# A change to a kernel

A Trainium2 kernel in Tile for eight cores. Each change is traced through the code before it is run; then its result is given, and at the end why.

## The reference

~~~python
import numpy as np
import jax
import jax.numpy as jnp
def _softmax(x, axis=-1):
    return jax.nn.softmax(x, axis=axis)
def _gelu(x):
    return jax.nn.gelu(x, approximate=True)
def _silu(x):
    return jax.nn.silu(x)
def _sigmoid(x):
    return jax.nn.sigmoid(x)
def _layernorm(x, axis=-1, eps=1e-05):
    m = jnp.mean(x, axis=axis, keepdims=True)
    v = jnp.var(x, axis=axis, keepdims=True)
    return (x - m) / jnp.sqrt(v + eps)
def _scatter_add(tgt, idx, src, axis=0):
    return tgt.at[idx].add(src)
def _segment_sum(src, seg, n):
    return jax.ops.segment_sum(src, seg, n)
kernel_name = 'mk_seq_postln_d1_jaxref_r4_a902ff'
def setup_float32(seed: int=0):
    np.random.seed(seed)
    _w = jnp.asarray
    def _L0_attn_setup():
        import jax, jax.numpy as jnp
        import numpy as np
        DIM = 256
        N_HEADS = 16
        HEAD_DIM = DIM // N_HEADS
        SCALE = HEAD_DIM ** (-0.5)
        key = jax.random.key(0)
        k1, k2, k3 = jax.random.split(key, 3)
        x = jax.random.normal(k1, (4, 512, DIM), dtype=jnp.float32)
        w_qkv = jax.random.normal(k2, (DIM, 3 * DIM), dtype=jnp.float32) * DIM ** (-0.5)
        w_proj = jax.random.normal(k3, (DIM, DIM), dtype=jnp.float32) * DIM ** (-0.5)
        b_proj = jnp.zeros((DIM,), dtype=jnp.float32)
        return {'x': x, 'w_qkv': w_qkv, 'w_proj': w_proj, 'b_proj': b_proj}
    _L0_attn_in = _L0_attn_setup()
    def _L0_ffn_setup():
        import jax, jax.numpy as jnp
        import numpy as np
        B, C, D = (2, 512, 256)
        I = 512
        E, K = (8, 2)
        CF = 1.25
        key = jax.random.key(0)
        k1, k2, k3, k4 = jax.random.split(key, 4)
        scale = 0.02
        return {'hidden_states': jax.random.normal(k1, (B, C, D), jnp.float32), 'Wg': jax.random.normal(k2, (E, D), jnp.float32) * scale, 'W1': jax.random.normal(k3, (E, D, 2 * I), jnp.float32) * scale, 'W2': jax.random.normal(k4, (E, I, D), jnp.float32) * scale}
    _L0_ffn_in = _L0_ffn_setup()
    _d = {'L0_attn_x': _L0_attn_in['x'], 'L0_attn_w_qkv': _L0_attn_in['w_qkv'], 'L0_attn_w_proj': _L0_attn_in['w_proj'], 'L0_attn_b_proj': _L0_attn_in['b_proj'], 'L0_ffn_Wg': _L0_ffn_in['Wg'], 'L0_ffn_W1': _L0_ffn_in['W1'], 'L0_ffn_W2': _L0_ffn_in['W2']}
    _x0 = _d['L0_attn_x']
    _d['L0_attn_x'] = jax.random.normal(jax.random.fold_in(jax.random.key(0), 1), (32, 512, 256), dtype=_x0.dtype)
    del _x0
    return _d
def reference_float32(L0_attn_x, L0_attn_w_qkv, L0_attn_w_proj, L0_attn_b_proj, L0_ffn_Wg, L0_ffn_W1, L0_ffn_W2):
    def _L0_attn_ref(x, w_qkv, w_proj, b_proj):
        import jax, jax.numpy as jnp
        import numpy as np
        DIM = 256
        N_HEADS = 16
        HEAD_DIM = DIM // N_HEADS
        SCALE = HEAD_DIM ** (-0.5)
        b, s, d = x.shape
        qkv = (x @ w_qkv).reshape(b, s, 3, N_HEADS, HEAD_DIM)
        q, k, v = jnp.moveaxis(qkv, 2, 0)
        scores = jnp.einsum('bqhd,bkhd->bhqk', q, k) * SCALE
        attn = jax.nn.softmax(scores, axis=-1)
        out = jnp.einsum('bhqk,bkhd->bqhd', attn, v).reshape(b, s, d)
        return out @ w_proj + b_proj
    def _L0_ffn_ref(hidden_states, Wg, W1, W2):
        import jax, jax.numpy as jnp
        import numpy as np
        B, C, D = (2, 512, 256)
        I = 512
        E, K = (8, 2)
        CF = 1.25
        Bx, Cx, d = hidden_states.shape
        N = Bx * Cx
        cap = int(N * K * CF / E)
        x = hidden_states.reshape(N, d)
        logits = x @ Wg.T
        top_v, top_i = jax.lax.top_k(logits, K)
        gates = jax.nn.softmax(top_v, axis=-1)
        flat_e = top_i.reshape(N * K)
        gates_f = gates.reshape(N * K)
        tok = jnp.repeat(jnp.arange(N), K)
        onehot = jax.nn.one_hot(flat_e, E, dtype=jnp.int32)
        pos = jnp.cumsum(onehot, axis=0) - 1
        pos_f = jnp.take_along_axis(pos, flat_e[:, None], axis=1)[:, 0]
        keep = pos_f < cap
        pos_safe = jnp.where(keep, pos_f, cap)
        exp_batches = jnp.zeros((E, cap, d), x.dtype).at[flat_e, pos_safe].set(x[tok], mode='drop')
        h = jnp.einsum('ecd,edf->ecf', exp_batches, W1)
        inp, gate = jnp.split(h, 2, axis=-1)
        h = jax.nn.gelu(inp, approximate=False) * gate
        exp_out = jnp.einsum('eci,eid->ecd', h, W2)
        gathered = exp_out[flat_e, jnp.minimum(pos_safe, cap - 1)]
        contrib = jnp.where(keep, gates_f, 0.0)[:, None] * gathered
        out = jax.ops.segment_sum(contrib, tok, num_segments=N)
        return out.reshape(Bx, Cx, d)
    x = L0_attn_x
    x = _layernorm(x + _L0_attn_ref(x, L0_attn_w_qkv, L0_attn_w_proj, L0_attn_b_proj), axis=-1)
    x = _layernorm(x + _L0_ffn_ref(x, L0_ffn_Wg, L0_ffn_W1, L0_ffn_W2), axis=-1)
    return x
_drawn_inputs = setup_float32
def setup_float32(seed=0):
    import zlib
    import numpy as np
    out = dict(_drawn_inputs(seed))
    spreads = {'L0_attn_b_proj': (0.0, 0.1)}
    factors = {'L0_ffn_Wg': 3.652, 'L0_ffn_W1': 3.188, 'L0_ffn_W2': 3.181}
    for name, (base, spread) in spreads.items():
        noise = np.random.default_rng([zlib.crc32(name.encode()), seed]).standard_normal(out[name].shape)
        drawn = base * np.exp(spread * noise) if base else spread * noise
        out[name] = jnp.asarray(drawn.astype(out[name].dtype))
    for name, factor in factors.items():
        out[name] = (out[name] * factor).astype(out[name].dtype)
    return out
def setup_inputs():
    return {k: jnp.asarray(v).astype(jnp.bfloat16) for k, v in setup_float32(0).items()}
def reference(**inputs):
    out = reference_float32(**{k: v.astype(jnp.float32) for k, v in inputs.items()})
    return jax.tree.map(lambda v: v.astype(jnp.bfloat16), out)
~~~

## The kernel

This version passes the check below. Parts that the changes do not touch are left out, as marked.

~~~python
from concourse import mybir, bass
from concourse.bass import IndirectOffsetOnAxis
from concourse.ap import dram_disjoint_views
from concourse.libnrt import PhysicalAddress
from concourse.replica_groups import get_dma_mask_from_physical, logical_to_physical_core_id
BF = mybir.dt.bfloat16
F32 = mybir.dt.float32
I32 = mybir.dt.int32
U32 = mybir.dt.uint32
AF = mybir.ActivationFunctionType
ALU = mybir.AluOpType
AX = mybir.AxisListType
ET = mybir.EngineType
EPS = 1e-5
NB = 4
NT = 16
NU = 2
UOF = [0, 0, 0, 1]
UB0 = [UOF.index(u) for u in range(NU)]
UBL = [NB - 1 - UOF[::-1].index(u) for u in range(NU)]
UT0 = [4 * b for b in UB0]
UT = [4 * UOF.count(u) for u in range(NU)]
R = 128 * max(UT)
R1 = R + 128
NJ = [2 * n + 7 for n in UT]
NJM = max(NJ)
TRASH = 256 * max(UT)
W = 260
CAP = 5120
DEN_LO = 1e-24
DEN_HI = 1e33
HP = 400
SYNC = mybir.DependencyInfo(mybir.DependencyClass.Sync, mybir.DependencyReason.DATA)
NOSYNC = mybir.DependencyInfo(mybir.DependencyClass.NoSync, mybir.DependencyReason.DATA)
WHY = "the value is clamped or a count where it is made"
def input_shard_spec():
    return {"L0_attn_x": (("core_a", "core_b", "hbm"), None, None)}
def kernel(tc, ins, outs):
# ... lines 39 to 42 left out
    bp_d = ins["L0_attn_b_proj"]
    wg_d = ins["L0_ffn_Wg"]
# ... lines 45 to 48 left out
    st = ExitStack()
    cp = st.enter_context(tc.sbuf_pool(name="const", bufs=1))
    ps = st.enter_context(tc.tile_pool(name="ps", bufs=1, space=bass.MemoryType.PSUM))
    dr = st.enter_context(tc.tile_pool(name="dr", bufs=1, space=bass.MemoryType.DRAM))
    def pm(shape, dt=F32):
        return ps.tile(shape, dt, tag="m", bufs=3, name="m")
    V, G, S, P = nc.vector, nc.gpsimd, nc.scalar, nc.tensor
    def rsqrt(out_, var, n, pool):
        hv = pool.tile([128, n], F32, name="hv", bufs=2)
        V.tensor_scalar(hv[:], var, EPS, None, op0=ALU.add)
        sh = pool.tile([128, n], I32, name="sh", bufs=2)
        V.tensor_scalar(sh[:], hv[:].bitcast(I32), 1, None, op0=ALU.arith_shift_right)
        V.tensor_scalar(hv[:], hv[:], -0.5, None, op0=ALU.mult)
        y = pool.tile([128, n], F32, name="yn", bufs=2)
        V.tensor_scalar(y[:].bitcast(I32), sh[:], -1.0, 1597463007.0, op0=ALU.mult, op1=ALU.add)
        yield
        for i in range(3):
            t = pool.tile([128, n], F32, name="tn", bufs=2)
# ... lines 67 to 70 left out
    ident = cp.tile([128, 128], BF, name="ident")
    G.memset(ident[:], 0.0)
    G.affine_select(out=ident[:], in_=ident[:], compare_op=ALU.not_equal, fill=1.0, base=0,
                    pattern=[[-1, 128]], channel_multiplier=1)
    x_sb = [cp.tile([128, 4, 256], BF, name=f"x_sb{b}") for b in range(NB)]
    def load_x(b):
        nc.sync.dma_start(out=x_sb[b][:], in_=x_d[b].rearrange("(t p) d -> p t d", p=128))
    load_x(0)
    wq_raw = cp.tile([128, 2, 768], BF, name="wq_raw")
    nc.scalar.dma_start(out=wq_raw[:], in_=wqkv_d.rearrange("(c p) f -> p c f", p=128))
    for b in range(1, NB):
        load_x(b)
    wp_pad = cp.tile([128, 4, 264], BF, name="wp_pad")
    G.memset(wp_pad[:], 0.0)
    wp_v = wp_d.rearrange("(m q a p r) d -> p q r m a d", m=2, q=2, a=2, p=2)
    wg_raw = cp.tile([8, 256], BF, name="wg_raw")
    brow = cp.tile([1, 8], BF, name="brow")
    bias = cp.tile([128, 256], BF, name="bias")
    bT = cp.tile([128, 2], BF, name="bT")
    for j in range(4):
        for m in range(2):
            nc.scalar.dma_start(out=wp_pad[32 * j:32 * j + 16, 2 * m:2 * m + 2, 0:256], in_=wp_v[j // 2][j % 2][:, m])
    nc.scalar.dma_start(out=wg_raw[:], in_=wg_d[:, :])
    nc.scalar.dma_start(out=bias[:], in_=bp_d[:].unsqueeze(0).to_broadcast([128, 256]))
    nc.scalar.dma_start(out=bT[:], in_=bp_d.rearrange("(c p) -> p c", p=128))
    hrow = cp.tile([128, 4], F32, name="hrow")
    for a in range(4):
        V.tensor_reduce(hrow[:, a:a + 1], ident[:].rearrange("p (j a r) -> p j a r", a=4, r=16)[:, :, a, :],
                        axis=AX.XY, op=ALU.add)
    v_aug = [cp.tile([128, 4, 16, 32], BF, name=f"v_aug{b}") for b in range(2)]
    for b in range(2):
        G.memset(v_aug[b][:], 1.0)
    upper = cp.tile([128, 128], BF, name="upper")
# ... lines 104 to 106 left out
    ones = cp.tile([128, 128], BF, name="ones")
    V.memset(ones[:], 1.0)
    it = cp.tile([128, 8], I32, name="it")
    G.iota(it[:], pattern=[[-1, 8]], base=8, channel_multiplier=0)
    w8 = cp.tile([128, 8], F32, name="w8")
    V.tensor_copy(w8[:], it[:])
    i8 = cp.tile([128, 8], F32, name="i8")
    V.tensor_scalar(i8[:], w8[:], -1.0, 8.0, op0=ALU.mult, op1=ALU.add)
    er = cp.tile([128, 8], F32, name="er")
    V.tensor_scalar(er[:], i8[:], float(R1), None, op0=ALU.mult)
    negh = cp.tile([128, 4], F32, name="negh")
    V.memset(negh[:], -0.5)
    itj = cp.tile([128, NJM], I32, name="itj")
    G.iota(itj[:], pattern=[[1, NJM]], base=0, channel_multiplier=0)
    jt = cp.tile([128, NJM], F32, name="jt")
    V.tensor_copy(jt[:], itj[:])
    itr = cp.tile([128, 8, 8], I32, name="itr")
    G.iota(itr[:], pattern=[[1, 8], [-1, 8]], base=0, channel_multiplier=0)
    tri = cp.tile([128, 8, 8], F32, name="tri")
    V.tensor_scalar(tri[:], itr[:], 0.0, None, op0=ALU.is_gt)
    reset = cp.tile([128, 8, 5], F32, name="reset")
    V.memset(reset[:], 1.0)
    V.memset(reset[:, :, 0:1], 0.0)
    zero = cp.tile([128, 15, W], BF, name="zero")
    V.memset(zero[:], 0.0)
    V.tensor_scalar(zero[:, :, 257], jt[:, 0:15], 16.0, float(TRASH), op0=ALU.mult, op1=ALU.add)
    xf = cp.tile([128, NT, W // 2], F32, name="xf")
    x1 = xf[:].bitcast(BF)
    itt = cp.tile([128, NT], I32, name="itt")
# ... lines 136 to 138 left out
    mv = cp.tile([128, NT, 2], F32, name="mv")
    rstd = cp.tile([128, NT], F32, name="rstd")
    lraw = cp.tile([128, NT, 8], F32, name="lraw")
    den = cp.tile([128, 8, 32], F32, name="den")
    oh = [cp.tile([128, NT, 8], F32, name=f"oh{k}") for k in range(2)]
    slot = cp.tile([128, NT, 8], F32, name="slot")
    tidx = cp.tile([128, NT, 8], U32, name="tidx")
    tval = cp.tile([128, NT, 8], F32, name="tval")
    gt = [cp.tile([128, NT], F32, name=f"gt{k}") for k in range(2)]
    cum = [cp.tile([128, 8, 5], F32, name=f"cum{b}") for b in range(NB)]
    cnt = [c[:, :, 4] for c in cum]
    wreg = [cp.tile([1, NJ[u]], I32, name=f"wreg{u}") for u in range(NU)]
    rreg = [cp.tile([1, NJ[u]], I32, name=f"rreg{u}") for u in range(NU)]
    ej = [cp.tile([128, NJ[u]], F32, name=f"ej{u}") for u in range(NU)]
    wall = cp.tile([128, 8, 3072], BF, name="wall")
    wallf = wall[:].rearrange("p e f -> p (e f)")
    xs_d = [dr.tile([8 * R1 + 7 * 128, W], BF, name=f"xs_d{u}") for u in range(NU)]
    yt_d = [dr.tile([TRASH + 16 * 15, 256], BF, name=f"yt_d{u}") for u in range(NU)]
# ... lines 157 to 159 left out
    wgT = cp.tile([128, 2, 8], BF, name="wgT")
    swg = cp.tile([128, 8], F32, name="swg")
    def setup_proj():
# ... lines 163 to 167 left out
        for g in range(4):
# ... lines 169 to 171 left out
            wpT = ap.tile([128, 2, 128], BF, name="wpT", bufs=2)
# ... lines 173 to 178 left out
        yield 500
        t = pm([1, 8])
        for c in range(2):
            P.matmul(t[:], lhsT=bT[:, c:c + 1], rhs=wgT[:, c, :], start=c == 0, stop=c == 1)
        V.tensor_copy(brow[:], t[:])
        t = pm([128, 8])
        for c in range(2):
            P.matmul(t[:], lhsT=ones[:], rhs=wgT[:, c, :], start=c == 0, stop=c == 1)
        V.tensor_scalar(swg[:], t[:], -1.0, None, op0=ALU.mult)
        yield 200
    def clear_xs(u, tag):
        er_ = rp.tile([1, 8], I32, name="crow", bufs=1)
        V.tensor_copy(er_[:], cnt[UBL[u]][0:1])
        yield
        rr = nc.values_load_multi_w_load_instructions(er_[:], engines=[ET.SP], min_val=0, max_val=8 * R1 - 128,
                                                      skip_runtime_bounds_check_because=WHY)[1]
        for e, r in enumerate(rr):
            i = nc.sync.dma_start(out=xviews[u][e][bass.ds(r, 128), :], in_=zero[:, e, :])
            tc.declare_no_dep(i.ins, group=f"scatter{u}{tag}", reason="no assignment has a slot there")
    def weights():
        for e in range(8):
            for c in range(2):
                yield wall[:, e, 1024 * c:1024 * c + 1024], w1_d[e][128 * c:128 * c + 128, :]
            yield wall[:, e, 2048:3072].rearrange("p (c d) -> p c d", c=4), w2_d[e].rearrange("(c p) d -> p c d", p=128)
    weight_pieces = list(weights())
    def load_weights(n=1):
        for dst, src in [weight_pieces.pop(0) for _ in range(min(n, len(weight_pieces)))]:
            i = G.dma_start(out=dst, in_=src)
            if "qk" in T:
                tc.add_manual_dep(i.ins, T["qk"].ins.name, SYNC, reason="small transfers stay quick")
    T = {"guard": False}
    def few(n, g):
        return g if T["guard"] else n
    def prep_items(b):
        def xt():
            xT = ap.tile([128, 2, 512], BF, name="xT", bufs=few(3, 1))
            T["xT", b] = xT
            for c in range(2):
                t = pm([128, 512], BF)
                for k in range(4):
                    P.transpose(t[:, 128 * k:128 * k + 128], x_sb[b][:, k, 128 * c:128 * c + 128], ident[:])
                (S.copy if b == 0 and c else V.tensor_copy)(xT[:, c, :], t[:])
                yield 512
        def v(k):
            xT = T["xT", b]
            t = pm([128, 2, 256])
            for s in range(2):
                for c in range(2):
                    P.matmul(t[:, s, :], lhsT=xT[:, c, 128 * (k + s):128 * (k + s) + 128], rhs=wq_raw[:, c, 512:768],
                             start=c == 0, stop=c == 1)
                    yield 256
            V.tensor_copy(v_aug[b % 2][:, k:k + 2, :, 0:16], t[:].rearrange("p s (h r) -> p s h r", r=16))
        def q(m):
            if m == 0:
                T["q", b] = ap.tile([128, 2, 512], BF, name="q", bufs=2)
            t = pm([128, 512])
            for c in range(2):
                P.matmul(t[:], lhsT=wq_raw[:, c, 128 * m:128 * m + 128], rhs=T["xT", b][:, c, :], start=c == 0, stop=c == 1)
                yield 512
            V.tensor_copy(T["q", b][:, m, :], t[:])
        def k(m):
            if m == 0:
                T["k", b] = ap.tile([128, 8, 512], BF, name="k", bufs=2)
            t = pm([128, 512])
            for c in range(2):
                P.matmul(t[:], lhsT=wq_raw[:, c, 256 + 128 * m:384 + 128 * m], rhs=T["xT", b][:, c, :], start=c == 0, stop=c == 1)
                yield 512
            kf = ap.tile([128, 512], BF, name="kf", bufs=few(2, 1))
            (S.copy if b == 0 and m == 0 else V.tensor_copy)(kf[:], t[:])
            for a in range(4):
                (G if a > 1 and b else V).tensor_scalar(T["k", b][:, 4 * m + a, :], kf[:], hrow[:, a:a + 1], None, op0=ALU.mult)
        return dict(x=xt(), q0=q(0), k0=k(0), v0=v(0), v2=v(2), q1=q(1), k1=k(1))
    def prep_order(d):
        return [d[k] for k in ("x", "q0", "k0", "v0", "v2", "q1", "k1")]
    queue = []
    dq = []
    late = []
    def need(*key):
        while not T.get(key):
            assert dq, key
            small()
    def small(n=1):
        while dq and n > 0:
            try:
                next(dq[0])
                n -= 1
            except StopIteration:
                dq.pop(0)
    def pump(cols):
        while queue and cols > 0:
            try:
                cols -= next(queue[0])
            except StopIteration:
                queue.pop(0)
    def drain():
        pump(1 << 30)
    def run(*gens):
        for g in gens:
            for _ in g:
                pass
    def prep_guard(b):
        xT = T["xT", b]
        indcol = ap.tile([128, 1], F32, name="indcol")
        V.tensor_reduce(indcol[:], ident[:].rearrange("p (j r) -> p j r", r=32)[:, :, 16], axis=AX.X, op=ALU.add)
        pads = []
        for i in range(2):
            dst = ap.tile([128, 8, 512], BF, name="k", bufs=2)
            for g in range(4):
                m, a = g // 2, g % 2
                w = ap.tile([128, 2, 4, 32], BF, name="wpad", bufs=1)
# ... lines 289 to 302 left out
        for qt in range(4):
            mx = ap.tile([128, 16], F32, name="mx", bufs=1)
            for h in range(16):
                g, j = h // 4, h % 4
                t = pm([128, 512])
                P.matmul(t[:], lhsT=qT[32 * j:32 * j + 32, g, 128 * qt:128 * qt + 128],
                         rhs=kT[32 * j:32 * j + 32, g, :], start=True, stop=True)
                V.tensor_reduce(mx[:, h:h + 1], t[:], axis=AX.X, op=ALU.max)
            mm = ap.tile([128, 16, 32], BF, name="mm", bufs=1)
            V.memset(mm[:], 0.0)
            V.tensor_scalar(mm[:, :, 16], mx[:], -1.0, None, op0=ALU.mult)
            t = pm([128, 4, 128], BF)
            for g in range(4):
                P.transpose(t[:, g, :], mm[:, 4 * g:4 * g + 4, :].rearrange("p j r -> p (j r)"), ident[:])
            V.tensor_tensor(qT[:, 0:4, 128 * qt:128 * qt + 128], qT[:, 0:4, 128 * qt:128 * qt + 128], t[:], op=ALU.add)
        T["q", b], T["k", b] = qT, kT
    def attention(b, plan, guard=False):
        pend = None
        def av_step(g, kc, es):
            if kc == 0:
                T["av"] = ps.tile([128, 512], F32, tag="av", bufs=1, name="av")
# ... lines 324 to 327 left out
            if kc == 3:
                a = ap.tile([128, 512], F32, name="avs", bufs=few(5, 3))
                V.tensor_copy(a[:], av[:])
                if g % 2 == 0:
                    T["dd"] = dr.tile([8, 512], F32, name="dd", bufs=3)
                dd = T["dd"][4 * (g % 2):4 * (g % 2) + 4, :]
                nc.sync.dma_start(out=dd, in_=a[16:128:32, :])
                if guard:
                    normalise(b, g, [a], dd)
                elif g == 3 or (g == 2 and b == NB - 1):
                    dq.insert(0, normalise_here(b, g, a))
                    normalise(b, g, [], dd)
                elif g == 0:
                    T["a"] = a
                elif g == 1:
                    normalise(b, 0, [T["a"], a], T["dd"])
                else:
                    normalise(b, g, [a], dd)
        def normalise(b, g, aa, dd):
            n = len(aa) or 1
            dn = den[64 * (g % 2):64 * (g % 2) + 64 * n, 2 * b + g // 2, :]
            s = {}
            def load():
                nc.sync.dma_start(out=dn, in_=dd[:].rearrange("h (a f) -> (h a) f", f=32))
            def rec():
                r = ap.tile([128, 32], F32, name="rec", bufs=few(3, 1))
                p = slice(64 * (g % 2), 64 * (g % 2) + 64 * n)
                V.reciprocal(r[p, :], dn)
                s["rd"] = dr.tile([8, 512], F32, name="rd", bufs=3)
                nc.sync.dma_start(out=s["rd"][0:4 * n, :].rearrange("h (a f) -> (h a) f", f=32), in_=r[p, :])
            def back():
                s["rb"] = ap.tile([128, 2, 512], F32, name="rb", bufs=1)
                for j in range(4):
                    nc.sync.dma_start(out=s["rb"][32 * j:32 * j + 32, 0:n, :],
                                      in_=s["rd"][0:4 * n, :].rearrange("(i j) q -> j i q", j=4)[j].unsqueeze(0).to_broadcast([32, n, 512]))
            def scale():
                for i, a in enumerate(aa):
                    oT = ap.tile([128, 512], BF, name="oT", bufs=4)
                    G.tensor_tensor(oT[:], a[:], s["rb"][:, i, :], op=ALU.mult)
                    T["oT", b, g + i] = oT
            todo = [[1, load], [3, rec], [5, back], [8, scale]] if aa else [[1, load]]
            if guard:
                for _, f in todo:
                    f()
            else:
                late.extend(todo)
        def normalise_here(b, g, a):
            rf = ap.tile([128, 512], F32, name="rf", bufs=1)
            V.stream_shuffle(rf[:], a[:], [16 + i % 16 for i in range(32)])
            yield
            for c in range(4):
                V.reciprocal(rf[:, 128 * c:128 * c + 128], rf[:, 128 * c:128 * c + 128])
                yield
            oT = ap.tile([128, 512], BF, name="oT", bufs=4)
            V.tensor_tensor(oT[:], a[:], rf[:], op=ALU.mult)
            T["oT", b, g] = oT
            yield
        steps = [(g, kc) for g in range(4) for kc in range(4)]
        def scores(g, kc, pr):
            if True:
                sc = ps.tile([128, 2, 512], F32, tag="sc", bufs=2, name="sc")
                for jj in range(2):
                    if guard:
                        rows, gq, gk = slice(32 * (2 * pr + jj), 32 * (2 * pr + jj) + 32), g, g
                    else:
                        rows, gq, gk = slice(64 * jj, 64 * jj + 64), g // 2, 2 * g + pr
                    T["qk"] = P.matmul(sc[:, jj, :], lhsT=T["k", b][rows, gk, 128 * kc:128 * kc + 128],
                             rhs=T["q", b][rows, gq, :], start=True, stop=True)
                e = ap.tile([128, 2, 512], BF, name="e", bufs=few(6, 4))
                S.activation(e[:], sc[:], AF.Exp, scale=0.25)
            return e
        for s, (g, kc) in enumerate(steps):
            for w in plan.get(s, []):
                if callable(w):
                    w()
                else:
                    queue.append(w)
            e0 = scores(g, kc, 0)
            pump(700)
            small(2)
            e1 = scores(g, kc, 1)
            if pend:
# ... lines 410 to 418 left out
    def tick():
        for item in late:
            item[0] -= 1
        for item in [x for x in late if x[0] == 0]:
            late.remove(item)
            item[1]()
    def tail_items(b, tag=""):
        def residual():
            xb = ap.tile([128, 4, 256], F32, name="xb", bufs=1)
            G.tensor_tensor(xb[:], x_sb[b][:], bias[:].unsqueeze(1).to_broadcast([128, 4, 256]), op=ALU.add)
            T["xb", b] = xb
            yield 0
        def proj(k):
            n = 4 * b + k
            xT = T["xT", b]
            y = pm([128, 264])
            for g in range(4):
                P.matmul(y[:], lhsT=T["oT", b, g][:, 128 * k:128 * k + 128], rhs=wp_pad[:, g, :], start=g == 0, stop=False)
                yield 264
            P.matmul(y[:, 256:264], lhsT=ones[0:1, :], rhs=brow[:], start=False, stop=False)
            for c in range(2):
                P.matmul(y[:, 256:264], lhsT=xT[:, c, 128 * k:128 * k + 128], rhs=wgT[:, c, :], start=False, stop=c == 1)
            yield 100
            z = ap.tile([128, 256], F32, name="z1", bufs=4)
            T["z1", n] = z
            V.tensor_tensor(z[:], y[:, 0:256], T["xb", b][:, k, :], op=ALU.add)
            V.tensor_copy(lraw[:, n, :], y[:, 256:264])
            if k == 3:
                dq.append(post(b, tag))
        return [residual()] + [proj(k) for k in range(4)]
    def post(b, tag):
        sl = slice(4 * b, 4 * b + 4)
        bn = rp.tile([128, 4, 6], F32, name="bn", bufs=2)
# ... lines 452 to 457 left out
        ve = rp.tile([128, 4], F32, name="ve", bufs=2)
# ... lines 459 to 481 left out
    def bc(a, n=4):
        return a.unsqueeze(2).to_broadcast([128, n, 8])
    def bce(a, n=4):
        return a.unsqueeze(1).to_broadcast([128, n, 8])
    def t8(name, n=4):
        return rp.tile([128, n, 8], F32, name=name, bufs=1)
    def tn(name, n=4):
        return rp.tile([128, n], F32, name=name, bufs=1)
    def route(b, tag):
# ... lines 491 to 493 left out
        idx = rp.tile([128, 4, 2], F32, name="idx", bufs=1)
# ... lines 495 to 499 left out
        sel = rp.tile([128, 4, 8], BF, name="sel", bufs=1)
# ... lines 501 to 509 left out
        c5 = rp.tile([128, 8, 5], F32, name="c5", bufs=1)
# ... lines 511 to 526 left out
        for k in range(2):
            si = rp.tile([128, 4], U32, name=f"si{k}", bufs=2)
# ... lines 529 to 542 left out
    def table(u, tag=""):
        yield from clear_xs(u, tag)
        ti = rp.tile([128, 8], I32, name="ti", bufs=1)
        V.scalar_tensor_tensor(ti[:], cnt[UBL[u]], 127.0, er[:], op0=ALU.add, op1=ALU.subtract)
        V.tensor_scalar(ti[:], ti[:], 7, None, op0=ALU.arith_shift_right)
        tf = rp.tile([128, 8], F32, name="tf", bufs=1)
        V.tensor_copy(tf[:], ti[:])
        tcum = rp.tile([128, 8], F32, name="tcum", bufs=1)
# ... lines 551 to 553 left out
        ge = rp.tile([128, NJM, 8], F32, name="ge", bufs=1)[:, 0:n, :]
        V.tensor_tensor(ge, tcum[:].unsqueeze(1).to_broadcast([128, n, 8]),
                        jt[:, 0:n].unsqueeze(2).to_broadcast([128, n, 8]), op=ALU.is_le)
        ef = rp.tile([1, NJM], F32, name="ef", bufs=1)[:, 0:n]
# ... lines 558 to 564 left out
        bf = rp.tile([1, NJM], F32, name="bf", bufs=1)[:, 0:n]
# ... lines 566 to 573 left out
    def regs(t, j0, n, eng, hi):
        return nc.values_load_multi_w_load_instructions(t[0:1, j0:j0 + n], engines=[eng], min_val=0, max_val=hi,
                                                        skip_runtime_bounds_check_because=WHY)[1]
    def moe_regs(u):
        pe, sp = [], []
        for j0 in range(0, NJ[u], 8):
            n = min(8, NJ[u] - j0)
            pe.extend(regs(wreg[u], j0, n, ET.PE, 7 * 3072))
            sp.extend(regs(rreg[u], j0, n, ET.SP, 8 * R1 + 6 * 128))
        return pe, sp
    def moe0(u, j, rg):
        xg = rp.tile([128, W // 2], F32, name="xg", bufs=8)
        nc.sync.dma_start(out=xg[:].bitcast(BF), in_=xs_d[u][bass.ds(rg[1][j], 128), :])
        T["xg", u, j] = xg
    def moe1a(u, j):
        xg = T.pop(("xg", u, j))
        xb = xg[:].bitcast(BF)
        t = pm([128, 2, 128], BF)
        for c in range(2):
            P.transpose(t[:, c, :], xb[:, 128 * c:128 * c + 128], ident[:])
        xgT = rp.tile([128, 2, 128], BF, name="xgT", bufs=4)
        S.copy(xgT[:], t[:])
        T["xgT", u, j] = xgT
        di = rp.tile([128, 1], U32, name="di", bufs=8)
        V.scalar_tensor_tensor(di[:], xg[:, 129:130], ej[u][:, j:j + 1], xg[:, 128:129], op0=ALU.not_equal, op1=ALU.add)
        T["di", u, j] = di
    def moe1b(u, j, rg):
        pe, xgT = rg[0], T["xgT", u, j]
        h = ps.tile([128, 2, 512], F32, tag="sc", bufs=2, name="h")
        for i in range(2):
            for f in range(4):
                for c in range(2):
                    P.matmul(h[:, i, 128 * f:128 * f + 128], rhs=xgT[:, c, :],
                             lhsT=wallf[:, bass.ds(pe[j] + (c * 1024 + i * 512 + f * 128), 128)], start=c == 0, stop=c == 1)
        gl = rp.tile([128, 512], BF, name="gl", bufs=2)
        S.activation(gl[:], h[:, 0, :], AF.Gelu)
        hm = rp.tile([128, 512], BF, name="hm", bufs=4)
        V.tensor_tensor(hm[:], gl[:], h[:, 1, :], op=ALU.mult)
        T["hm", u, j] = hm
    def moe2b(u, j, rg):
        pe, hm = rg[0], T["hm", u, j]
        y = pm([128, 256])
        for c in range(4):
            P.matmul(y[:], lhsT=hm[:, 128 * c:128 * c + 128], rhs=wallf[:, bass.ds(pe[j] + (2048 + c * 256), 256)],
                     start=c == 0, stop=c == 3)
        ysb = rp.tile([128, 256], BF, name="ysb", bufs=6)
        S.copy(ysb[:], y[:])
        i = G.indirect_dma_start(out=yt_d[u][:, :], out_offset=IndirectOffsetOnAxis(ap=T["di", u, j][:], axis=0),
                                 in_=ysb[:], in_offset=None)
        key = f"result{u}{T['guard']}"
        tc.declare_no_dep(i.ins, group=key, reason="every assignment has a row of its own; the spare rows are not read")
        tc.add_to_no_dep_group(key, i.ins)
    def pipeline(work, rg, at={}):
        done = [0, 0]
        def ahead(k, n):
            while done[k] < min(n, len(work)):
                u, j = work[done[k]]
                if u not in rg:
                    break
                if k == 1:
                    moe1a(u, j)
                elif ("xg", u, j) not in T:
                    moe0(u, j, rg[u])
                done[k] += 1
        ahead(0, 5)
        ahead(1, 2)
        for i in range(len(work) + 2):
            for f in at.get(i, []):
                f()
            if i < len(work):
                ahead(0, i + 6)
                ahead(1, i + 2)
                moe1b(*work[i], rg[work[i][0]])
            small(1)
            if i >= 2:
                moe2b(*work[i - 2], rg[work[i - 2][0]])
            small(1)
    rp = st.enter_context(tc.sbuf_pool(name="rp", bufs=1))
    man = st.enter_context(tc.manual_schedule(engines={ET.PE, ET.SP, ET.DVE, ET.Activation, ET.Pool}))
    mp = st.enter_context(tc.sbuf_pool(name="mp", bufs=1))
    ax = ExitStack()
    ap = ax.enter_context(tc.sbuf_pool(name="ap", bufs=1))
    pr = [prep_items(b) for b in range(NB)]
    rg = {}
    def names(b, *keys):
        return [pr[b][k] for k in keys]
    def front(*gens):
        return lambda: queue.__setitem__(slice(0, 0), list(gens))
    def plan(**kw):
        return {int(k[1:]) if k[0] == "w" else k: v for k, v in kw.items()}
    def settle(b):
        run(*prep_order(pr[b]))
    def rg0():
        need("table", 0)
        rg[0] = moe_regs(0)
    run(*names(0, "x", "q0", "k0"))
    attention(0, plan(w0=names(0, "v0", "v2"), drain=0, w1=names(0, "q1", "k1"), w3=[setup_proj()],
                      w6=list(prep_order(pr[1]))))
    settle(1)
    attention(1, plan(w0=prep_order(pr[2]), w5=[front(*tail_items(0))]))
    settle(2)
    attention(2, plan(w0=prep_order(pr[3]), w5=[front(*tail_items(1))]))
    settle(3)
    attention(3, plan(w5=[front(*tail_items(2))], w15=[rg0, lambda: [moe0(0, j, rg[0]) for j in range(5)]]))
    def all_late():
        while late:
            late.pop(0)[1]()
    bad = cp.tile([128, 1], BF, name="bad")
    def in_range():
        b1 = rp.tile([128, 2], F32, name="b1")
        dall = den[:].rearrange("p a f -> p (a f)")
        V.tensor_reduce(b1[:, 0:1], dall, axis=AX.X, op=ALU.max)
        V.tensor_reduce(b1[:, 1:2], dall, axis=AX.X, op=ALU.min)
        yield
        b2 = rp.tile([128, 2], F32, name="b2")
        V.tensor_scalar(b2[:, 0:1], b1[:, 0:1], DEN_HI, None, op0=ALU.is_gt)
        V.tensor_scalar(b2[:, 1:2], b1[:, 1:2], DEN_LO, None, op0=ALU.is_lt)
        V.tensor_tensor(bad[:], b2[:, 0:1], b2[:, 1:2], op=ALU.add)
        yield
        fp = pm([128, 1])
        P.matmul(fp[:], lhsT=ones[:], rhs=bad[:], start=True, stop=True)
        yield
        V.tensor_copy(ctot[:, 8:9], fp[:])
    call = mp.tile([128, 8, 9], F32, name="call")
    ctot = mp.tile([128, 9], F32, name="ctot")
    prev = mp.tile([128, NU, 8], F32, name="prev")
    def exchange():
        V.tensor_tensor(ctot[:, 0:8], cnt[UBL[0]], cnt[UBL[1]], op=ALU.add)
        with tc.collective(replica_groups=[list(range(8))], shared_outs=[call[:]], sems=1) as cc:
            (recv,) = cc.sems
            inc = cc.remote_dma_broadcast_einops(call[:], ctot[:], remote_sem=recv, repeat="R p f -> S p R f")
            cc.wait_inc(recv, inc, acquire=[call[:]])
        yield
        yield
        yield
        yield
        pid = V.partition_id()
        lower = mp.tile([128, 8, 8], F32, name="lower")
        V.scalar_tensor_tensor(call[:, :, 0:8], er[:].unsqueeze(1).to_broadcast([128, 8, 8]), -2.0, call[:, :, 0:8],
                               op0=ALU.mult, op1=ALU.add)
        V.tensor_tensor(lower[:], call[:, :, 0:8].rearrange("p r e -> p e r"),
                        tri[:, bass.ds(pid, 1), :].to_broadcast([128, 8, 8]), op=ALU.mult)
        V.tensor_reduce(prev[:, 0, :], lower[:], axis=AX.X, op=ALU.add)
        V.tensor_tensor(prev[:, 0, :], prev[:, 0, :], er[:], op=ALU.subtract)
        V.tensor_tensor(prev[:, 1, :], prev[:, 0, :], cnt[UBL[0]], op=ALU.add)
        V.tensor_tensor(prev[:, 1, :], prev[:, 1, :], er[:], op=ALU.subtract)
        yield
    def gates(u):
        sl = slice(UT0[u], UT0[u] + UT[u])
        kp = mp.tile([128, max(UT), 8], F32, name="kp", bufs=1)[:, 0:UT[u], :]
        V.tensor_tensor(kp, slot[:, sl, :], bce(prev[:, u, :], UT[u]), op=ALU.add)
        V.tensor_scalar(kp, kp, float(CAP), None, op0=ALU.is_lt)
        for k in range(2):
            w = mp.tile([128, max(UT), 8], F32, name="gw", bufs=1)[:, 0:UT[u], :]
            V.tensor_tensor(w, kp, oh[k][:, sl, :], op=ALU.mult)
            sf = mp.tile([128, max(UT)], F32, name="gsf", bufs=2)[:, 0:UT[u]]
            V.tensor_reduce(sf, w, axis=AX.X, op=ALU.add)
            V.tensor_tensor(gt[k][:, sl], gt[k][:, sl], sf, op=ALU.mult)
            yield
    fin = mp.tile([128, NT, 256], BF, name="fin")
    def gather(u, n0, w):
        r = mp.tile([128, 4, 2, 256], BF, name="r", bufs=2)
        nc.sync.dma_start(out=r[:, 0:w], in_=yt_d[u][256 * n0:256 * (n0 + w), :].rearrange("(n p k) d -> p n k d", p=128, k=2))
        for i in range(w):
            T["r", u, n0 + i] = r[:, i]
    def combine(u, n0, w=4, last=True):
        zs, mv2 = [], mp.tile([128, w, 2], F32, name="mv2", bufs=2)
        for i in range(w):
            n = UT0[u] + n0 + i
            r = T["r", u, n0 + i]
            z = mp.tile([128, 256], F32, name="z", bufs=6)
            V.scalar_tensor_tensor(z[:], r[:, 0], gt[0][:, n:n + 1], x1[:, n, 0:256], op0=ALU.mult, op1=ALU.add)
            V.scalar_tensor_tensor(z[:], r[:, 1], gt[1][:, n:n + 1], z[:], op0=ALU.mult, op1=ALU.add)
            yield
            bn = mp.tile([128, 6], F32, name="bn2", bufs=4)
            V.bn_stats(bn[:], z[:])
            V.bn_aggr(mv2[:, i, :], bn[:])
            zs.append(z)
            yield
        rr2 = mp.tile([128, w], F32, name="rr2", bufs=2)
        if last:
            yield from rsqrt(rr2[:], mv2[:, :, 1], w, mp)
        else:
            V.tensor_scalar(rr2[:], mv2[:, :, 1], EPS, None, op0=ALU.add)
            G.tensor_tensor(rr2[:], rr2[:], negh[:, 0:w], op=ALU.pow)
            yield
            yield
        nm = mp.tile([128, w], F32, name="nm", bufs=2)
        V.scalar_tensor_tensor(nm[:], mv2[:, :, 0], -1.0, rr2[:], op0=ALU.mult, op1=ALU.mult)
        yield
        for i in range(w):
            if last and i % 2:
                V.tensor_scalar(fin[:, UT0[u] + n0 + i, :], zs[i][:], mv2[:, i, 0:1], rr2[:, i:i + 1], op0=ALU.subtract, op1=ALU.mult)
            else:
                S.activation(fin[:, UT0[u] + n0 + i, :], zs[i][:], AF.Identity, scale=rr2[:, i:i + 1], bias=nm[:, i:i + 1])
        T["combined", u, n0] = True
        yield
    def ship(cc, ev, pieces, eng, dma):
        t0 = pieces[0][0]
        outv = out.rearrange("(r b) (t p) d -> p (b t) r d", b=4, p=128)
        for arm in tc.SwitchCoreId(eng, n=256):
            r, base = arm.logical % 8, arm.logical - arm.logical % 8
            phys = [logical_to_physical_core_id(base + i, arm.node_id_4) for i in range(8)]
            to = PhysicalAddress.from_phys(phys[0], node_id=arm.node_id_4)
            masks = [0] + [get_dma_mask_from_physical(phys[i], phys[0]) for i in range(1, 8)]
            assert phys[r] == arm.pa.phys
            if r == 0:
                cc.wait_entry_barrier(synchronizes=[ev[:]])
            for t, w, sem in pieces:
                if r:
                    cc.remote_dma(ev[:, r, t - t0:t - t0 + w, :].rearrange("p t d -> p (t d)"),
                                  fin[:, t:t + w, :].rearrange("p t d -> p (t d)"), remote_sem=sem,
                                  pid=to.pnc, routing_id=to.rid, dma_engine_mask=masks[r])
                else:
                    dma(out=outv[:, t:t + w, 0, :], in_=fin[:, t:t + w, :])
                    cc.wait_inc(sem, sum(bin(m).count("1") for m in masks), acquire=[ev[:, :, t - t0:t - t0 + w, :]])
                    for i in range(w):
                        dma(out=outv[:, t + i, 1:8, :], in_=ev[:, 1:8, t - t0 + i, :])
    def rg1():
        need("table", 1)
        rg[1] = moe_regs(1)
    def later():
        yield from in_range()
        yield from exchange()
        for u in range(NU):
            yield from gates(u)
        T["gates",] = True
    def tail3():
        need("oT", 3, 3)
        run(*tail_items(3))
        dq.append(later())
    ex = ExitStack()
    def ship_first(q):
        need("combined", 0, 4 * q)
        if q == 0:
            ax.close()
            ep = ex.enter_context(tc.sbuf_pool(name="ep", bufs=1))
            T["ev"] = [ep.tile([128, 8, 4, 256], BF, name=f"ev{i}") for i in range(UT[0] // 4)]
        ev = T["ev"][q]
        with tc.collective(replica_groups=[list(range(8))], shared_outs=[ev[:]], sems=1, stream=f"first{q}") as cc:
            ship(cc, ev, [(4 * q, 4, cc.sems[0])], [ET.Pool, ET.SP], nc.sync.dma_start)
    def ship_again(q):
        ev = ey.tile([128, 8, 1024], BF, name="ev", bufs=2)
        with tc.collective(replica_groups=[list(range(8))], shared_outs=[ev[:]], sems=1) as cc:
            (recv,) = cc.sems
            inc = cc.remote_dma_broadcast_einops(ev[:], fin[:, 4 * q:4 * q + 4, :].rearrange("p t d -> p (t d)"),
                                                 remote_sem=recv, repeat="R p f -> S p R f")
            cc.wait_inc(recv, inc, acquire=[ev[:]])
        for r in range(8):
            nc.sync.dma_start(out=out[4 * r + q].rearrange("(t p) d -> p t d", p=128),
                              in_=ev[:, r, :].rearrange("p (t d) -> p t d", t=4))
    def first_part(n0):
        need("gates")
        gather(0, n0, 4)
        dq.append(combine(0, n0, last=False))
    drain()
    all_late()
    work = [(u, j) for u in range(NU) for j in range(NJ[u])]
    n = NJ[0]
    at = {3: [tail3], n - 7: [rg1]}
    for q in range(3):
        at.setdefault(n + 3 + 4 * q, []).append(lambda q=q: first_part(4 * q))
        at.setdefault(n + 7 + 4 * q, []).append(lambda q=q: ship_first(q))
    pipeline(work, rg, at)
    small(1 << 20)
    ex.close()
    gf = mp.tile([1, 1], F32, name="gf")
    V.tensor_reduce(gf[:], call[0:1, :, 8], axis=AX.X, op=ALU.add)
    fi = mp.tile([1, 1], I32, name="fi")
    V.tensor_copy(fi[:], gf[:])
    _, (flag,) = nc.values_load_multi_w_load_instructions(fi[:], min_val=0, max_val=1024, skip_runtime_bounds_check_because=WHY)
    with tc.If(flag > 0):
        T["guard"] = True
        with tc.sbuf_pool(name="apx", bufs=1) as ap:
            for b in range(NB):
                d = prep_items(b)
                run(d["x"], d["v0"], d["v2"])
                prep_guard(b)
                attention(b, {}, True)
                run(*tail_items(b, "x"))
                small(1 << 20)
        rgx = {u: moe_regs(u) for u in range(NU)}
        pipeline(work, rgx)
        run(exchange())
        for u in range(NU):
            run(gates(u))
        for n in range(0, UT[0], 4):
            gather(0, n, 4)
            run(combine(0, n))
        with tc.sbuf_pool(name="ey", bufs=1) as ey:
            for q in range(3):
                ship_again(q)
    ez = st.enter_context(tc.sbuf_pool(name="ez", bufs=1))
    ev = ez.tile([128, 8, 4, 256], BF, name="ev")
    for n in range(0, UT[1], 2):
        gather(1, n, 2)
    for n in range(0, UT[1], 2):
        run(combine(1, n, 2))
    with tc.collective(replica_groups=[list(range(8))], shared_outs=[ev[:]], sems=UT[1], stream="second") as cc:
        ship(cc, ev, [(UT0[1] + i, 1, cc.sems[i]) for i in range(UT[1])], [ET.Pool, ET.SP], nc.sync.dma_start)
    st.close()
~~~

## The check

Each version is built for the chip and then run in the instruction-level simulator with its race detector on. The run must end, and the outputs must be finite and agree with the reference within bounds. A version can fail by a data race, a semaphore race, a deadlock, NaN or inf, wrong values, a read of memory that it has not written, or a refusal by the build. The simulator fills memory that was never written with NaN and refuses most reads of bytes that still belong to an earlier tile. Tile gives a tile its slot at its first write; tiles of one tag take their slots in the order in which the code first writes them, while other ready work may be reordered; a deadlock over slots is found when the kernel is built.

## Change 1, to the kernel above

~~~diff
--- before.py
+++ after.py
@@ -89,10 +89,10 @@
     bT = cp.tile([128, 2], BF, name="bT")
     for j in range(4):
         for m in range(2):
-            nc.scalar.dma_start(out=wp_pad[32 * j:32 * j + 16, 2 * m:2 * m + 2, 0:256], in_=wp_v[j // 2][j % 2][:, m])
-    nc.scalar.dma_start(out=wg_raw[:], in_=wg_d[:, :])
-    nc.scalar.dma_start(out=bias[:], in_=bp_d[:].unsqueeze(0).to_broadcast([128, 256]))
-    nc.scalar.dma_start(out=bT[:], in_=bp_d.rearrange("(c p) -> p c", p=128))
+            nc.sync.dma_start(out=wp_pad[32 * j:32 * j + 16, 2 * m:2 * m + 2, 0:256], in_=wp_v[j // 2][j % 2][:, m])
+    nc.sync.dma_start(out=wg_raw[:], in_=wg_d[:, :])
+    nc.sync.dma_start(out=bias[:], in_=bp_d[:].unsqueeze(0).to_broadcast([128, 256]))
+    nc.sync.dma_start(out=bT[:], in_=bp_d.rearrange("(c p) -> p c", p=128))
     hrow = cp.tile([128, 4], F32, name="hrow")
     for a in range(4):
         V.tensor_reduce(hrow[:, a:a + 1], ident[:].rearrange("p (j a r) -> p j a r", a=4, r=16)[:, :, a, :],
@@ -334,7 +334,7 @@
                 nc.sync.dma_start(out=dd, in_=a[16:128:32, :])
                 if guard:
                     normalise(b, g, [a], dd)
-                elif g == 3 or (g == 2 and b == NB - 1):
+                elif g == 3 or (g == 2 and b >= NB - 2):
                     dq.insert(0, normalise_here(b, g, a))
                     normalise(b, g, [], dd)
                 elif g == 0:
@@ -601,20 +601,26 @@
         pe, xgT = rg[0], T["xgT", u, j]
         h = ps.tile([128, 2, 512], F32, tag="sc", bufs=2, name="h")
         for i in range(2):
-            for f in range(4):
-                for c in range(2):
-                    P.matmul(h[:, i, 128 * f:128 * f + 128], rhs=xgT[:, c, :],
-                             lhsT=wallf[:, bass.ds(pe[j] + (c * 1024 + i * 512 + f * 128), 128)], start=c == 0, stop=c == 1)
+            for c in range(2):
+                P.matmul(h[:, i, :], lhsT=xgT[:, c, :], rhs=wallf[:, bass.ds(pe[j] + (c * 1024 + i * 512), 512)],
+                         start=c == 0, stop=c == 1)
         gl = rp.tile([128, 512], BF, name="gl", bufs=2)
         S.activation(gl[:], h[:, 0, :], AF.Gelu)
-        hm = rp.tile([128, 512], BF, name="hm", bufs=4)
+        hm = rp.tile([128, 512], BF, name="hm", bufs=3)
         V.tensor_tensor(hm[:], gl[:], h[:, 1, :], op=ALU.mult)
         T["hm", u, j] = hm
+    def moe2a(u, j):
+        t = pm([128, 4, 128], BF)
+        for c in range(4):
+            P.transpose(t[:, c, :], T["hm", u, j][:, 128 * c:128 * c + 128], ident[:])
+        hT = rp.tile([128, 4, 128], BF, name="hT", bufs=3)
+        S.copy(hT[:], t[:])
+        T["hT", u, j] = hT
     def moe2b(u, j, rg):
-        pe, hm = rg[0], T["hm", u, j]
+        pe, hT = rg[0], T["hT", u, j]
         y = pm([128, 256])
         for c in range(4):
-            P.matmul(y[:], lhsT=hm[:, 128 * c:128 * c + 128], rhs=wallf[:, bass.ds(pe[j] + (2048 + c * 256), 256)],
+            P.matmul(y[:], lhsT=hT[:, c, :], rhs=wallf[:, bass.ds(pe[j] + (2048 + c * 256), 256)],
                      start=c == 0, stop=c == 3)
         ysb = rp.tile([128, 256], BF, name="ysb", bufs=6)
         S.copy(ysb[:], y[:])
@@ -623,7 +629,7 @@
         key = f"result{u}{T['guard']}"
         tc.declare_no_dep(i.ins, group=key, reason="every assignment has a row of its own; the spare rows are not read")
         tc.add_to_no_dep_group(key, i.ins)
-    def pipeline(work, rg, at={}):
+    def pipeline(work, rg, at={}, rate=1):
         done = [0, 0]
         def ahead(k, n):
             while done[k] < min(n, len(work)):
@@ -644,10 +650,12 @@
                 ahead(0, i + 6)
                 ahead(1, i + 2)
                 moe1b(*work[i], rg[work[i][0]])
-            small(1)
+            small(rate)
+            if 1 <= i <= len(work):
+                moe2a(*work[i - 1])
+            small(rate)
             if i >= 2:
                 moe2b(*work[i - 2], rg[work[i - 2][0]])
-            small(1)
     rp = st.enter_context(tc.sbuf_pool(name="rp", bufs=1))
     man = st.enter_context(tc.manual_schedule(engines={ET.PE, ET.SP, ET.DVE, ET.Activation, ET.Pool}))
     mp = st.enter_context(tc.sbuf_pool(name="mp", bufs=1))
@@ -674,7 +682,7 @@
     settle(2)
     attention(2, plan(w0=prep_order(pr[3]), w5=[front(*tail_items(1))]))
     settle(3)
-    attention(3, plan(w5=[front(*tail_items(2))], w15=[rg0, lambda: [moe0(0, j, rg[0]) for j in range(5)]]))
+    attention(3, plan(w3=[front(*tail_items(2))]))
     def all_late():
         while late:
             late.pop(0)[1]()
@@ -732,7 +740,7 @@
             yield
     fin = mp.tile([128, NT, 256], BF, name="fin")
     def gather(u, n0, w):
-        r = mp.tile([128, 4, 2, 256], BF, name="r", bufs=2)
+        r = ep.tile([128, 4, 2, 256], BF, name="r", bufs=3)
         nc.sync.dma_start(out=r[:, 0:w], in_=yt_d[u][256 * n0:256 * (n0 + w), :].rearrange("(n p k) d -> p n k d", p=128, k=2))
         for i in range(w):
             T["r", u, n0 + i] = r[:, i]
@@ -741,7 +749,7 @@
         for i in range(w):
             n = UT0[u] + n0 + i
             r = T["r", u, n0 + i]
-            z = mp.tile([128, 256], F32, name="z", bufs=6)
+            z = ep.tile([128, 256], F32, name="z", bufs=6)
             V.scalar_tensor_tensor(z[:], r[:, 0], gt[0][:, n:n + 1], x1[:, n, 0:256], op0=ALU.mult, op1=ALU.add)
             V.scalar_tensor_tensor(z[:], r[:, 1], gt[1][:, n:n + 1], z[:], op0=ALU.mult, op1=ALU.add)
             yield
@@ -803,17 +811,14 @@
         run(*tail_items(3))
         dq.append(later())
     ex = ExitStack()
+    ep = None
     def ship_first(q):
         need("combined", 0, 4 * q)
-        if q == 0:
-            ax.close()
-            ep = ex.enter_context(tc.sbuf_pool(name="ep", bufs=1))
-            T["ev"] = [ep.tile([128, 8, 4, 256], BF, name=f"ev{i}") for i in range(UT[0] // 4)]
         ev = T["ev"][q]
         with tc.collective(replica_groups=[list(range(8))], shared_outs=[ev[:]], sems=1, stream=f"first{q}") as cc:
             ship(cc, ev, [(4 * q, 4, cc.sems[0])], [ET.Pool, ET.SP], nc.sync.dma_start)
     def ship_again(q):
-        ev = ey.tile([128, 8, 1024], BF, name="ev", bufs=2)
+        ev = ep.tile([128, 8, 1024], BF, name="ev", bufs=2)
         with tc.collective(replica_groups=[list(range(8))], shared_outs=[ev[:]], sems=1) as cc:
             (recv,) = cc.sems
             inc = cc.remote_dma_broadcast_einops(ev[:], fin[:, 4 * q:4 * q + 4, :].rearrange("p t d -> p (t d)"),
@@ -822,19 +827,26 @@
         for r in range(8):
             nc.sync.dma_start(out=out[4 * r + q].rearrange("(t p) d -> p t d", p=128),
                               in_=ev[:, r, :].rearrange("p (t d) -> p t d", t=4))
-    def first_part(n0):
+    def first_part():
+        nonlocal ep
         need("gates")
-        gather(0, n0, 4)
-        dq.append(combine(0, n0, last=False))
+        ax.close()
+        ep = ex.enter_context(tc.sbuf_pool(name="ep", bufs=1))
+        T["ev"] = [ep.tile([128, 8, 4, 256], BF, name=f"ev{i}") for i in range(UT[0] // 4)]
+        for n0 in range(0, UT[0], 4):
+            gather(0, n0, 4)
+    def first_combine():
+        for n0 in range(0, UT[0], 4):
+            dq.append(combine(0, n0, last=False))
     drain()
     all_late()
+    rg0()
     work = [(u, j) for u in range(NU) for j in range(NJ[u])]
     n = NJ[0]
-    at = {3: [tail3], n - 7: [rg1]}
+    at = {5: [tail3], n - 6: [rg1], n + 2: [first_part], n + 4: [first_combine]}
     for q in range(3):
-        at.setdefault(n + 3 + 4 * q, []).append(lambda q=q: first_part(4 * q))
-        at.setdefault(n + 7 + 4 * q, []).append(lambda q=q: ship_first(q))
-    pipeline(work, rg, at)
+        at[n + 9 + 4 * q] = [lambda q=q: ship_first(q)]
+    pipeline(work, rg, at, 2)
     small(1 << 20)
     ex.close()
     gf = mp.tile([1, 1], F32, name="gf")
@@ -857,14 +869,14 @@
         run(exchange())
         for u in range(NU):
             run(gates(u))
-        for n in range(0, UT[0], 4):
-            gather(0, n, 4)
-            run(combine(0, n))
-        with tc.sbuf_pool(name="ey", bufs=1) as ey:
-            for q in range(3):
+        with tc.sbuf_pool(name="ey", bufs=1) as ep:
+            for n in range(0, UT[0], 4):
+                gather(0, n, 4)
+                run(combine(0, n))
+            for q in range(UT[0] // 4):
                 ship_again(q)
-    ez = st.enter_context(tc.sbuf_pool(name="ez", bufs=1))
-    ev = ez.tile([128, 8, 4, 256], BF, name="ev")
+    ep = st.enter_context(tc.sbuf_pool(name="ez", bufs=1))
+    ev = ep.tile([128, 8, 4, 256], BF, name="ev")
     for n in range(0, UT[1], 2):
         gather(1, n, 2)
     for n in range(0, UT[1], 2):
~~~

### Trace

1. The diff, hunk by hunk.
 - Setup: eleven loads (`wp_pad`, `wg_raw`, `bias`, `bT`) move from `nc.scalar` to `nc.sync`.
 - `av_step`: head group 2 of block 2 takes `normalise_here` (tags `rf`, `oT`, `avs`).
 - `moe1b`: operands swap, and `h` (tag "sc") becomes [token, feature]. `hm` goes from 4 to 3 slots. New `moe2a` (tag "m", new tag `hT`, 3 slots). `moe2b` reads `hT`.
 - `pipeline`: a `rate` and a `moe2a` call.
 - `attention(3)`: `tail_items(2)` at w3, and `rg0` with its preload dropped from w15.
 - `gather` and `combine`: `r` (now 3 slots) and `z` move from `mp` to `ep`.
 - `ep` opens in `first_part`. `ship_again` uses it.
 - The `at` table gets new keys, `rg0()` is called after `all_late()`, and `rate` is 2.
 - Guard and ending: pools "ey" and "ez" are bound to `ep`.

2. Setup loads. Each is a plain copy with equal dtypes, which the Trainium skill (DMA page) allows from SP as from ACT. `G.memset(wp_pad[:], 0.0)` precedes the `wp_pad` loads and overlaps them, so Tile orders them. This closes.

3. `normalise_here` for block 2. Is `T["oT", 2, 2]` set before `proj(0)` looks it up? Part of `attention` is left out, so the count uses the visible `small(2)`. The generator sets its key at its sixth `next`: one shuffle, four reciprocals, then `oT`. Group 2's last step is s = 11. With one step of `pend` lag it is inserted at step 12, and steps 13 to 15 give six. Group 3 is inserted after the loop, and steps 0 to 2 of `attention(3)` give six. At w3, `pump(700)` spends 0, 264, 264, 264 and looks up groups 0 to 2; group 3 comes at the following pump. Groups 0 and 1 come from `scale` eight ticks after step 8, at about step 0 of block 3. All are present on this count, as far as printed lines show.

4. `oT` slots. Four slots hold block 1's tiles until `tail_items(1)` has read them. That tail is 4 * (4 * 264 + 100) = 4624 columns from step 5, at 700 or more a step, finished by about step 11. The new DVE write of `oT(2, 2)` is near step 15. PE's reads are earlier in code order, so there is no cycle.

5. `moe1b` shapes. `lhsT=xgT[:, c, :]` is [128 d, 128 tokens]; `rhs` is 512 bf16 columns at `c*1024 + i*512`. The output `h[:, i, :]` is 512 fp32, exactly one bank, within the one-bank limit the Trainium skill (PSUM page) states. The last offset is 1024 + 512 + 512 = 2048, the end of W1's part. With `c` innermost, each bank has one group, start at c = 0 and stop at c = 1. Half 0 goes to Gelu, half 1 is the gate. `hm` is [token, 512].

6. `moe2a`. Four transposes of bf16 128x128 into a bf16 tile of 1 KiB in one bank, innermost runs even, nothing accumulates. `S.copy` reads PSUM and writes SBUF. `hT[:, c, :]` is [feature chunk c, token], and `moe2b` multiplies it with W2 rows of chunk c, `2048 + c*256`. The result is [token, 256] as before.

7. Pipeline trips. i = 0: `moe1b(0)`. i = 1: `moe1b(1)`, `moe2a(0)`. i = 2: `moe1b(2)`, `moe2a(1)`, `moe2b(0)`. i = 46: `moe2a(45)`, `moe2b(44)`. i = 47: `moe2b(45)`. `hm` has at most two live tiles in 3 slots, `hT` likewise. `xg` covers i+1 to i+5 in 8 slots, `di` i-2 to i+1 in 8. Every wait is on an instruction earlier in code order, so no deadlock.

8. Register loads. `rg0()` calls `need("table", 0)` after `drain()`, so `post(2)` is already in `dq`. `rg1` is at n - 6 = 25. Unit 1's first item is index 31, and `ahead(0, i + 6)` reaches it at i = 26, after the load. `tail3` at i = 5 comes well before. This closes.

9. `first_part` at n + 2 = 33. Unit 0's last item is index 30, and its `moe2b` is at i = 32, so every scatter is issued before `gather` and Tile orders the read after them. `need("gates")` runs `later()` first; `ax.close()` follows `tail3`, whose `proj` steps are the last printed users of `ap`.

10. Names and space. `nonlocal ep` binds the kernel's own `ep`, which `gather`, `combine` and `ship_again` share; the guard and the ending bind it before use. Space: `ep` is 48 + 12 + 6 = 66 KiB where 48 stood, while `mp` loses 8 + 6 and `rp` gains 3 - 1, a net 12 freed. The printed tiles of `ap` (`k` 16, `e` 12, `avs` 10, `xT` 6 and others) come to about 68 KiB. So 66 - 12 = 54 lies below what already fitted.

11. The combine schedule. `first_combine` at 35 appends three generators of 12 yields each; `small(2)` twice an iteration gives four, about nine iterations. `ship_first(q)` uses `need("combined", 0, 4 * q)`, which forces any remainder. Are all three shipped? The keys are `at[n + 9 + 4 * q]`. `UT[0]` is 4 * 3 = 12 and `UT[1]` is 4, so `NJ` is [31, 15] and n = 31. The keys are 40, 44 and 48.

12. Against the loop. `len(work)` is 31 + 15 = 46, and `for i in range(len(work) + 2)` runs i = 0 to 47. `for f in at.get(i, [])` never looks at 48. The old key for q = 2 was n + 7 + 8 = 46, inside the range. So `ship_first(2)` is never called.

13. Does anything else write those rows? After `pipeline` comes `small(1 << 20)`, which only empties `dq`; `ship_first` is never placed there. `ship_again` is inside `tc.If(flag > 0)`, taken only when a softmax denominator is out of range. The last collective ships `UT0[1] + i`, tiles 12 to 15. `ship` writes `outv[:, t:t + w, ...]`, and q = 2 means tiles 8 to 11, block 2 of every core. Those 8 of 32 output blocks get no write. All cores skip it alike, so no core waits for another and the run ends.

14. Weighing. The arithmetic changes, slots, space and ordering close on the printed lines. The lost call in step 12 holds on every schedule. The run should finish with a quarter of the output never written. That memory holds the simulator's NaN fill, and the kernel itself never reads it, so the forecast is NaN in the output rather than a refused read or finite wrong values.

Verdict before the run: it produces NaN or inf (chance of passing: 3 in 100).

### Result

The version gave wrong values.

~~~text
AssertionError: relative error 5.000841e-01 > 2e-2
assert 0.5000840910132637 < 0.02
~~~

## Trying a fix

Steps 11 to 13 found it: the key for `q` = 2 is 48, past the last `i`, 47, so tiles 8 to 11 are never shipped. Layernormed rows have nearly equal energy, so a quarter missing gives about sqrt(0.25) = 0.5, the message's 0.50008. Zeros there, not NaN, fit this finite number.

~~~diff
--- before.py
+++ after.py
@@ -846,5 +846,5 @@
     at = {5: [tail3], n - 6: [rg1], n + 2: [first_part], n + 4: [first_combine]}
     for q in range(3):
-        at[n + 9 + 4 * q] = [lambda q=q: ship_first(q)]
+        at[n + 8 + 4 * q] = [lambda q=q: ship_first(q)]
     pipeline(work, rg, at, 2)
     small(1 << 20)
~~~

The keys become 39, 43 and 47, all inside `range(len(work) + 2)`, so tiles 8 to 11 are shipped. `first_combine` queued its generators at 35, and `need` forces any remainder. The third collective now shares the run with the `ep` tiles, which already had their space. The excess of 0.2500841 over 0.25 leaves at most about 0.0092 for the rest, below 2e-2. The remaining risk is a race that involves the third shipment. Chance of passing: 88 in 100.

The patched version passed the check.

The pass confirms that the shipment of tiles 8 to 11 was the one fault that the check saw; the patched version was not run on a chip. The patch cures it: the store is issued at i = 47, the loop's last trip. It gives up one trip of delay for each of the three shipments, and no part of the change. No other key of `at` passes 47.

## Why change 1 failed

A callable in `at` runs only if its key is an index that the loop reaches, here 0 to `len(work) + 1`; `at.get(i, [])` reports nothing about a key that is never looked up. The rule comes from the code. Before the change the keys `n + 7 + 4 * q` ended at 46 and protected the lines. A chip would be harmed too, since the program has no store to those rows outside the guard; what they would hold is not run.

The trace in hindsight. Steps 11 to 13 reached the cause, and their numbers recount correctly.

Step 14 went wrong: "That memory holds the simulator's NaN fill, and the kernel itself never reads it". It carried the stated NaN fill of unwritten memory over to the kernel's output tensor unchecked. The message disagrees: the relative error is finite, and its size fits zeros. The printed sentence on the fill speaks of memory in general and does not single out the output tensors, so step 14 should have kept wrong values open beside NaN. With zeros in those rows, the nearly equal row norms from the reference's `_layernorm` would then have predicted about 0.5. The fault was known; only the form of the failure was misjudged.

The trace named no second fault, and the patched version, which passed with only the keys changed, showed none.

To carry over. When work is hung on loop indices in a table read with `at.get(i, [])`, compute every key with the real shapes and compare the largest with the loop's last index, because a key past the end loses its work without an error.
